# A change to a kernel

A Trainium2 kernel in raw Bass. Each change is traced through the code before it is run; then its result is given, and at the end why.

## The inputs

From the reference program:

~~~python
kernel_name = 'mk_lm_tower_d2_tok_ids256_r4_55a10f'
~~~

The reference program's inputs, by name, type and shape:

~~~text
x: int32 [8, 1024]
L0_tok_emb1: float32 [128, 64]
L0_tok_emb2: float32 [128, 64]
L0_tok_W: float32 [64, 128]
L0_tok_b: float32 [64]
L0_ffn_W1: float32 [64, 256]
L0_ffn_b1: float32 [256]
L0_ffn_Wg: float32 [256, 8]
L0_ffn_bg: float32 [8]
L0_ffn_Wd: float32 [8, 256, 64]
L0_ffn_bd: float32 [8, 64]
L1_attn_w1: float32 [128, 64]
L1_attn_b1: float32 [128]
L1_attn_wd: float32 [128, 1, 5]
L1_attn_bd: float32 [128]
L1_attn_gamma: float32 [128]
L1_attn_beta: float32 [128]
L1_attn_rmean: float32 [128]
L1_attn_rvar: float32 [128]
L1_attn_A: float32 [128]
L1_attn_Bm: float32 [128, 8]
L1_attn_Cm: float32 [128, 8]
L1_attn_Dv: float32 [128]
L1_attn_w2: float32 [64, 128]
L1_attn_b2: float32 [64]
L1_ffn_Wr: float32 [64, 64]
L1_ffn_br: float32 [64]
L1_ffn_W1: float32 [64, 64, 128]
L1_ffn_b1: float32 [64, 128]
L1_ffn_W2: float32 [64, 128, 64]
L1_ffn_b2: float32 [64, 64]
~~~

## The kernel

This version passes the check below. Parts that the changes do not touch are left out, as marked.

~~~python
from contextlib import ExitStack
import concourse.bass as bass
from concourse import mybir
ALU = mybir.AluOpType
ACT = mybir.ActivationFunctionType
AX = mybir.AxisListType.X
F32 = mybir.dt.float32
BF16 = mybir.dt.bfloat16
F16 = mybir.dt.float16
I32 = mybir.dt.int32
U32 = mybir.dt.uint32
P = 128
D = 64
SEQS, SEQ = 8, 1024
T = SEQ // P
HALVES = 2
PAIRS = SEQS // 2 // HALVES
TH = SEQS * T // HALVES
VOCAB = 128
HID = 256
CH = HID // P
E8 = 8
TAPS = 5
STATE = 8
EX = 64
HID2 = 128
TOP = 2
# ... lines 28 to 30 left out
GROUP = 4
GROUPS = BLOCKS // GROUP
SLOTS = BLOCKS * P
W65 = D + 1
PARTS = 3
# ... lines 36 to 38 left out
def lm_tower(nc, a, out):
    ctx = ExitStack()
    with ctx:
        def sb(name, shape, dt=F32):
            return ctx.enter_context(nc.sbuf_tensor(name, shape, dt))
        def sem(name):
            return ctx.enter_context(nc.semaphore(name))
# ... lines 46 to 48 left out
        table_parts = sb("table_parts", [VOCAB, 3, 2, D], BF16)
        ffn_w1 = sb("ffn_w1", [P, PARTS, HID], BF16)
        ffn_b1 = sb("ffn_b1", [P, CH])
        ffn_wg = sb("ffn_wg", [P, CH, E8])
        ffn_bg = sb("ffn_bg", [P, E8])
        ffn_wd = sb("ffn_wd", [P, CH, E8, D])
        ffn_bd = sb("ffn_bd", [T * E8, T, D])
        ssm_w1t = sb("ssm_w1t", [P, PARTS, P], BF16)
        ssm_col = sb("ssm_col", [P, 8])
        ssm_taps = sb("ssm_taps", [P, TAPS])
        ssm_bc = sb("ssm_bc", [P, 2, STATE])
        ssm_bn = sb("ssm_bn", [P, 6])
        ssm_w2bc = sb("ssm_w2bc", [P, D])
        ssm_w2d = sb("ssm_w2d", [P, D])
        ssm_b2 = sb("ssm_b2", [P, D])
        moe_wr = sb("moe_wr", [P, PARTS, EX], BF16)
        moe_br = sb("moe_br", [P, EX])
# ... lines 66 to 68 left out
        ident = sb("ident", [P, P])
        ident16 = sb("ident16", [P, P], F16)
        before = sb("before", [P, P], BF16)
# ... lines 72 to 74 left out
        rank_e8 = sb("rank_e8", [P, E8])
        idx_all = sb("idx_all", [P, 2, TH * P], BF16)
        h_all = sb("h_all", [P, HALVES * TH, D])
        xn_all = sb("xn_all", [P, HALVES * TH, 2 * D], F16)
        top_val = sb("top_val", [P, HALVES * TH, TOP])
        top_idx = sb("top_idx", [P, HALVES * TH, TOP])
        hots = sb("hots", [P, 2, 2, SEQ], BF16)
        hot = [hots[:, s, :, :] for s in range(2)]
        h = [sb(f"h{s}", [P, T, D]) for s in range(2)]
        xca = sb("xca", [P, EX * (TH + 1) // 2])
        xc, acc = (xca[:, k * T * D:(k + 1) * T * D].rearrange("p (t d) -> p t d", d=D) for k in range(2))
        seg_keep = xca[:, :].bitcast(BF16).rearrange("p (e t) -> p e t", e=EX)
        stat = sb("stat", [P, 6, T])
        stat_i = sb("stat_i", [P, T], I32)
        xn = [sb(f"xn{s}", [P, T, W65]) for s in range(2)]
        xs = [sb(f"xs{s}", [P, T, 4, D], F16) for s in range(2)]
        xt = [sb(f"xt{s}", [P, SEQ], F16) for s in range(2)]
# ... lines 92 to 98 stand in the diff
        fd = [sb(f"fd{s}", [P, T, E8]) for s in range(2)]
        fe = [sb(f"fe{s}", [P, T, E8]) for s in range(2)]
        selt = [sb(f"selt{s}", [T * E8, P]) for s in range(2)]
        pad = TAPS // 2
        up = sb("up", [P, 2, EX * (TH + 1) // 2])
        gst = sb("gst", [P, 2, EX * (TH + 1) // 2])
# ... lines 105 to 110 stand in the diff
            used[0] += cols
            return v if dt == F32 else v.bitcast(dt)
        emb, emb_t, tok_w = early(VOCAB, 2 * D), early(2 * D, VOCAB), early(D, 2 * D)
        tok_b, tok_wt, ssm_w2 = early(P, D), early(2 * D, D), early(D, P)
        ssm_w1 = early(P, 2 * D)
        table = early(VOCAB, 2 * D).rearrange("p (k d) -> p k d", k=2)
        ids = early(SEQS * T, P, I32)
        used[0] = EX * (TH + 1) // 2
# ... lines 119 to 126 left out
        yconv = [ht[:, s, 0, :] for s in range(2)]
        ysilu = [ht[:, s, 1, :] for s in range(2)]
# ... lines 129 to 151 left out
        wide = [ctx.enter_context(nc.psum_tensor(f"wide{i}", [P, 512], F32)) for i in range(4)]
        trp = [ctx.enter_context(nc.psum_tensor(f"trp{i}", [P, 512], F32)) for i in range(2)]
        outp = [ctx.enter_context(nc.psum_tensor(f"outp{i}", [P, 512], F32)) for i in range(2)]
# ... lines 155 to 174 left out
        hot_ready, xn_ready, ctx_done = sem("hot_ready"), sem("xn_ready"), sem("ctx_done")
        fd_ready, selp_ready, d_done = sem("fd_ready"), sem("selp_ready"), sem("d_done")
        conv_done, scan_done = sem("conv_done"), sem("scan_done")
        tok_mm, tr_ready, s_ready, pv_done = sem("tok_mm"), sem("tr_ready"), sem("s_ready"), sem("pv_done")
        h_ready, flog_ready, d_ready = sem("h_ready"), sem("flog_ready"), sem("d_ready")
        selt_mm, bd_ready, u_ready = sem("selt_mm"), sem("bd_ready"), sem("u_ready")
        mout_ready, rlog_ready = sem("mout_ready"), sem("rlog_ready")
        tanh_done, xt_ready, exp_done = sem("tanh_done"), sem("xt_ready"), sem("exp_done")
        gelu_done, fexp_done, selt_done = sem("gelu_done"), sem("fexp_done"), sem("selt_done")
        silu1_done, silu2_done, xn_saved = sem("silu1_done"), sem("silu2_done"), sem("xn_saved")
# ... lines 185 to 194 left out
        w1_loaded, w1_split, b2_loaded, split_step = sem("w1_loaded"), sem("w1_split"), sem("b2_loaded"), sem("split_step")
        out_ready, out_stored = sem("out_ready"), sem("out_stored")
        N_SETUP_LOADS = 27
        LN = ("attention", "experts8", "ssm", "router")
        TR = 2 * (3 + len(LN) - 1)
# ... lines 200 to 207 stand in the diff
            return row(v).to_broadcast([n, v.shape[0]])
        class Group:
            def __init__(self, i, n):
                self.i, self.n = i, n
# ... lines 212 to 215 left out
        def experts(eng, half, g):
            at = slice(g.n, g.n + 1) if g.i is None else bass.ds(g.i * 2 + g.n, 1)
# ... lines 218 to 236 left out
        def alone(eng):
            eng.sem_inc(waits_passed, 1)
# ... lines 239 to 326 left out
        def _(pool):
# ... lines 328 to 344 left out
            pool.tensor_tensor(ssm_bn[:, 5:6], ssm_bn[:, 4:5], ssm_bn[:, 3:4], ALU.pow).then_inc(bn_rstd, 1)
            at = 0
            for c in range(EX // STAGE_E):
                pool.wait_ge(w1_loaded, 32 * (c + 1))
                for part in range(PARTS):
# ... lines 350 to 352 left out
                    pool.wait_ge(split_step, at)
                    if part < PARTS - 1:
                        pool.tensor_tensor(moe_w1f, moe_w1f, dst, ALU.subtract).then_inc(split_step, 1)
                        at += 1
                        pool.wait_ge(split_step, at)
                pool.sem_inc(w1_split, 1)
            for half in range(HALVES):
                pool.wait_ge(rows_ready, half + 1)
                pool.wait_ge(xn_saved, 2 * PAIRS * (half + 1))
                if half == 0:
                    pool.wait_ge(zero_stored, 16 * HALVES * (SLOTS * D // P // (TH * D)))
                for t in range(TH):
                    for k in range(TOP):
                        pool.indirect_dma_start(
                            out=xs_dram[half][:, :],
                            out_offset=bass.IndirectOffsetOnAxis(ap=rows[half][:, k, t:t + 1], axis=0),
                            in_=xn_all[:, half * TH + t, :], in_offset=None).then_inc(scattered[half], 16)
            for half in range(HALVES):
                if half == 0:
                    pool.wait_ge(scattered[1], 16 * TOP * TH)
# ... lines 373 to 381 left out
        def _(act):
            act.wait_ge(setup_t, 5)
            act.activation(emb_t[:, :], trp[0][:, 0:P], ACT.Copy).then_inc(setup_c, 1)
            act.activation(tok_wt[:, :], trp[0][:, P:P + D], ACT.Copy).then_inc(setup_c, 1)
            act.activation(ssm_w1f, trp[0][:, 2 * P:3 * P], ACT.Copy).then_inc(setup_c, 1)
            act.activation(moe_b1[:, :], trp[0][:, 3 * P:3 * P + EX], ACT.Copy).then_inc(setup_c, 1)
            act.wait_ge(w_loaded, 16 * N_SETUP_LOADS)
            act.activation(ssm_bn[:, 2:3], ssm_col[:, 6:7], ACT.Exp).then_inc(decay_ready, 1)
            def evacuate(it, half, stage, s):
                for k, dst in enumerate((xt, xt_high, xt_low) if stage == 0 else (xt,)):
# ... lines 392 to 435 stand in the diff
                with act.Fori(0, PAIRS) as it:
                    main(it, half)
                for k in range(4):
                    act.wait_ge(cnt_mm, 4 * half + k + 1)
                    bank = (trp + outp)[k]
                    act.activation(cnt[:, 16 * k:16 * (k + 1), 1:TH + 1],
                                   bank[:, :].rearrange("p (e t) -> p e t", t=TH), ACT.Copy).then_inc(cnt_ready, 1)
                act.wait_ge(gdiff_ready, half + 1)
                act.activation(gates[:, half * TH:(half + 1) * TH, 2], gates[:, half * TH:(half + 1) * TH, 2],
                               ACT.Exp).then_inc(gexp_done, 1)
            for half in range(HALVES):
                def turned(g):
                    u = parity(g)
                    act.wait_ge(xbt_mm, g + (half * GROUPS + 1))
                    act.activation(xbt[:, u, :], trp[u][:, 0:GROUP * P // 2].bitcast(F16), ACT.Copy).then_inc(xbt_ready, 1)
                def hidden(g):
# ... lines 452 to 454 left out
                    for j, e in enumerate(es):
                        last = act.activation(hbt[:, u, j * P:(j + 1) * P], wide[u][:, j * P:(j + 1) * P], ACT.Relu,
                                              bias=moe_b1[:, bass.ds(e, 1)])
                    last.then_inc(hb_ready, 1)
                pipeline(act, turned, hidden)
        @block.tensor
        def _(pe):
            pe.wait_ge(consts, 9)
            pe.wait_ge(w_loaded, 16 * N_SETUP_LOADS)
            pe.transpose(trp[0][:, 0:P], emb[:, :], ident[:, :]).then_inc(setup_t, 1)
            pe.transpose(trp[0][:, P:P + D], tok_w[:, :], ident[0:D, 0:D]).then_inc(setup_t, 1)
            pe.transpose(trp[0][:, 2 * P:3 * P], ssm_w1[:, :], ident[:, :]).then_inc(setup_t, 1)
            pe.transpose(trp[1][:, 0:D], ssm_w2[:, :], ident[0:D, 0:D]).then_inc(setup_t, 1)
            pe.transpose(trp[0][:, 3 * P:3 * P + EX], moe_b1r, ident[0:EX, 0:EX]).then_inc(setup_t, 1)
            pe.wait_ge(setup_c, 2)
            for k in range(2):
                pe.matmul(outp[k][:, 0:D], emb_t[k * D:(k + 1) * D, :], tok_wt[k * D:(k + 1) * D, :],
                          start=True, stop=True).then_inc(table_mm, 1)
            pe.wait_ge(table_ready, 1)
            pe.wait_ge(setup_c, 4)
# ... lines 475 to 481 stand in the diff
                        pe.wait_ge(xt_ready, count(it, half, TR, n - 1))
                    alone(pe)
                    for t in range(T):
                        first = (1, 0, 2)[k]
                        rows_ = xs[s][:, t, first:first + 2, :].rearrange("p k d -> p (k d)")
                        last = pe.transpose(trp[n % 2][:, :].bitcast(F16)[:, t * P:(t + 1) * P], rows_, ident16[:, :])
                    last.then_inc(tr_ready, 1)
            def xt_there(it, half, stage, s):
                pe.wait_ge(xt_ready, count(it, half, TR, tr_index(stage, s) + (3 if stage == 0 else 1)))
            def by_parts(out_, weights, moving, weights_move=False):
                for part in range(PARTS):
                    w = weights(part)
# ... lines 494 to 592 stand in the diff
                pe.wait_ge(picks_ready, half + 1)
                for k in range(4):
                    pe.matmul((trp + outp)[k][:, :], ones[:, :],
                              picks[:, :, 16 * k:16 * (k + 1)].rearrange("p t e -> p e t"),
                              start=True, stop=True).then_inc(cnt_mm, 1)
                for k in range(4):
                    pe.matmul(wide[k][:, :], before[:, :], picks[:, 8 * k:8 * (k + 1), :].rearrange("p t e -> p (t e)"),
                              start=True, stop=True).then_inc(place_mm, 1)
                pe.wait_ge(eb_ready, half + 1)
                pe.matmul(outp[0][0:1, 0:BLOCKS], eb[:, :], ident[:, 0:BLOCKS], start=True, stop=True).then_inc(expert_mm, 1)
            pe.wait_ge(expert_ready, HALVES)
            pe.wait_ge(moe_loaded, 16)
            pe.wait_ge(w1_split, EX // STAGE_E)
            even_group = pe.alloc_register("even_group")
            odd_group = [None]
            for half in range(HALVES):
                before_ = half * GROUPS
                def turn(g):
# ... lines 611 to 616 left out
                    for j in range(GROUP):
                        last = pe.transpose(trp[u][:, 0:GROUP * P // 2].bitcast(F16)[:, j * P:(j + 1) * P], xb[:, u, j, :], ident16[:, :])
                    last.then_inc(xbt_mm, 1)
                def up_projection(g):
# ... lines 621 to 631 left out
                    last.then_inc(hb_mm, 1)
# ... lines 633 to 643 left out
        def _(dve):
            at = [0]
            base = [None]
            def step(ins):
                at[0] += 1
                ins.then_inc(dve_step, 1)
                dve.wait_ge(dve_step, at[0] if base[0] is None else base[0] + at[0])
# ... lines 651 to 692 left out
            dve.sem_inc(table_ready, 1)
# ... lines 694 to 701 left out
            dve.sem_inc(setup_done, 2)
            def bc(ap, shape):
                return ap.to_broadcast(shape)
            SH = [P, T, D]
            def layernorm(src, s):
                alone(dve)
                step(dve.tensor_reduce(stat[:, 0, :], src, AX, ALU.add))
                step(dve.tensor_scalar(stat[:, 0, :], stat[:, 0, :], 1.0 / D, None, ALU.mult))
                step(dve.tensor_tensor(xc[:, :, :], src, bc(stat[:, 0, :].unsqueeze(2), SH), ALU.subtract))
                step(dve.tensor_tensor(xn[s][:, :, 0:D], xc[:, :, :], xc[:, :, :], ALU.mult))
                step(dve.tensor_reduce(stat[:, 1, :], xn[s][:, :, 0:D], AX, ALU.add))
                step(dve.tensor_scalar(stat[:, 1, :], stat[:, 1, :], 1.0 / D, LN_EPS, ALU.mult, ALU.add))
                step(dve.tensor_scalar(stat_i[:, :], stat[:, 1, :].bitcast(I32), 1, None, ALU.arith_shift_right))
                step(dve.tensor_scalar(stat[:, 2, :].bitcast(I32), stat_i[:, :], -1.0, float(RSQRT_SEED), ALU.mult, ALU.add))
                for _ in range(3):
                    step(dve.scalar_tensor_tensor(stat[:, 3, :], stat[:, 2, :], -0.5, stat[:, 2, :], ALU.mult, ALU.mult))
                    step(dve.tensor_tensor(stat[:, 3, :], stat[:, 3, :], stat[:, 1, :], ALU.mult))
                    step(dve.scalar_tensor_tensor(stat[:, 2, :], stat[:, 3, :], 1.5, stat[:, 2, :], ALU.add, ALU.mult))
                step(dve.tensor_tensor(xn[s][:, :, 0:D], xc[:, :, :], bc(stat[:, 2, :].unsqueeze(2), SH), ALU.mult))
            def split(stage, s):
                step(dve.tensor_copy(xs[s][:, :, 1, :], xn[s][:, :, 0:D]))
                step(dve.tensor_tensor(xs[s][:, :, 2, :], xn[s][:, :, 0:D], xs[s][:, :, 1, :], ALU.subtract))
                if stage == 0:
# ... lines 725 to 730 stand in the diff
                    dve.sem_inc(hot_ready, 1)
                for s in range(2):
# ... lines 733 to 805 stand in the diff
                if half == 1:
                    dve.wait_ge(w1_split, EX // STAGE_E)
                for s in range(2):
                    step(dve.memset(up[:, s, 0:pad], 0.0))
                    step(dve.memset(up[:, s, pad + SEQ:2 * pad + SEQ], 0.0))
                looped(PAIRS, DVE_MAIN, lambda it, half=half: main(it, half))
                tiles = slice(half * TH, (half + 1) * TH)
                OH = [P, TH, EX]
                for k in range(TOP):
# ... lines 815 to 817 left out
                dve.sem_inc(picks_ready, 1)
                step(dve.tensor_tensor(gates[:, tiles, 2], top_val[:, tiles, 1], top_val[:, tiles, 0], ALU.subtract))
                dve.sem_inc(gdiff_ready, 1)
# ... lines 821 to 833 left out
                dve.sem_inc(eb_ready, 1)
# ... lines 835 to 849 left out
                dve.sem_inc(rows_ready, 1)
# ... lines 851 to 860 left out
                dve.sem_inc(expert_ready, 1)
            for u in range(2):
                dve.sem_inc(yb_stored[u], 16)
                dve.sem_inc(yb_ready, 1)
            dve.wait_ge(b2_loaded, 16)
            for half in range(HALVES):
                def results(g):
# ... lines 868 to 871 left out
                    for j, e in enumerate(es):
                        last = dve.tensor_tensor(yb[:, u, j, :], outp[u][:, j * D:(j + 1) * D],
                                                 moe_b2[:, bass.ds(e, 1), :].rearrange("p a n -> p (a n)"), ALU.add)
                    last.then_inc(yb_ready, 1)
                pipeline(dve, results)
            for g in range(SEQS):
                half, t0 = g * T // TH, g * T % TH
                tiles = slice(g * T, (g + 1) * T)
                dve.wait_ge(gathered[g], 16 * TOP * T)
                for k in range(TOP):
                    y = yg[half][:, k, t0:t0 + T, :]
# ... lines 883 to 889 stand in the diff
    from concourse import mybir as _mybir
    from concourse.bass_utils import run_bass_kernel_spmd as _run
    nc = _bacc.Bacc("TRN2", target_bir_lowering=False, num_devices=1)
    arrays, handles = {}, {}
# ... lines 894 to 897 left out
    result = nc.dram_tensor("out_0", (SEQS, SEQ, D), F32, kind="ExternalOutput").ap()
# ... lines 899 to 901 left out
~~~

## The check

Each version is built for the chip and then run in the instruction-level simulator with its race detector on. The run must end, and the outputs must be finite and agree with the reference within bounds. A version can fail by a data race, a semaphore race, a deadlock, NaN or inf, wrong values, a read of memory that it has not written, or a refusal by the build. The simulator fills memory that was never written with NaN and refuses most reads of bytes that still belong to an earlier tile.

## Change 1, to the kernel above

~~~diff
--- before.py
+++ after.py
@@ -92,7 +92,6 @@
         xt_high, xt_low = ([hots[:, s, k, :].bitcast(F16) for s in range(2)] for k in range(2))
         ering = sb("ering", [P, 4, 512])
         ht = sb("ht", [P, 2, CH, SEQ])
-        dtmp = ering[:, 0:2, :].rearrange("p a (e d) -> p a e d", d=D)
         gate = sb("gate", [P, 8, T, E8])
         gate1 = sb("gate1", [P, 4, T])
         selp = [sb(f"selp{s}", [P, T, E8]) for s in range(2)]
@@ -105,6 +104,7 @@
         lg = [up[:, s, pad:pad + T * EX].rearrange("p (t e) -> p t e", e=EX) for s in range(2)]
         v8 = [sb(f"v8{s}", [P, T, 8]) for s in range(2)]
         i8 = [sb(f"i8{s}", [P, T, 8], U32) for s in range(2)]
+        dtmp = [gst[:, s, 0:SEQ].rearrange("p (a e d) -> p a e d", a=2, d=D) for s in range(2)]
         used = [0]
         def early(rows_, cols, dt=F32):
             v = gst[0:rows_, used[0] // (EX * (TH + 1) // 2), used[0] % (EX * (TH + 1) // 2):][:, 0:cols]
@@ -200,8 +200,11 @@
         SJ = 2 * 2 * T
         def count(it, half, n, k):
             return it * n + (half * PAIRS * n + k)
+        ORDER = ((0, 0), (0, 1), (1, 0), (2, 0), (1, 1), (2, 1), (3, 0), (3, 1))
+        HALF = T // 2
         def tr_index(stage, s):
-            return 3 * s if stage == 0 else 6 + 2 * (stage - 1) + s
+            at = ORDER.index((stage, s))
+            return 3 * at if at < 2 else at + 4
         def row(v):
             return v.rearrange("(a n) -> a n", a=1)
         def bcast_rows(v, n):
@@ -392,44 +395,66 @@
                     n = tr_index(stage, s) + k
                     act.wait_ge(tr_ready, count(it, half, TR, n + 1))
                     act.activation(dst[s][:, :], trp[n % 2][:, :].bitcast(F16), ACT.Copy).then_inc(xt_ready, 1)
+            def tanh(it, half, s):
+                act.wait_ge(tok_mm, count(it, half, 2, s + 1))
+                act.activation(h[s][:, :, :].rearrange("p t d -> p (t d)"), outp[s][:, :], ACT.Tanh).then_inc(tanh_done, 1)
+            def exponentials(it, half, s, first, last):
+                for j in range(s * 2 * T + first, s * 2 * T + last):
+                    act.wait_ge(s_ready, count(it, half, SJ, j + 1))
+                    if j >= 4:
+                        act.wait_ge(pv_done, count(it, half, SJ, j - 3))
+                    act.activation(ering[:, j % 4, :], wide[j % 4][:, :], ACT.Exp, scale=D ** -0.5).then_inc(exp_done, 1)
+            def gelu(it, half, s):
+                for c in range(CH):
+                    for g in range(2):
+                        q = (s * CH + c) * 2 + g
+                        act.wait_ge(h_ready, count(it, half, 8, q + 1))
+                        act.activation(ht[:, s, c, g * 512:(g + 1) * 512], wide[q % 4][:, :], ACT.Gelu,
+                                       bias=ffn_b1[:, c:c + 1]).then_inc(gelu_done, 1)
+            def gate_exp(it, half, s):
+                act.wait_ge(fd_ready, count(it, half, 2, s + 1))
+                act.activation(fe[s][:, :, :], fd[s][:, :, :], ACT.Exp).then_inc(fexp_done, 1)
+            def selection(it, half, s):
+                act.wait_ge(selt_mm, count(it, half, 2, s + 1))
+                act.activation(selt[s][:, :], outp[s][0:T * E8, 64:64 + P], ACT.Copy).then_inc(selt_done, 1)
+            def silu1(it, half, s):
+                for g in range(2):
+                    act.wait_ge(u_ready, count(it, half, 4, s * 2 + g + 1))
+                    act.activation(up[:, s, pad + g * 512:pad + (g + 1) * 512], wide[s * 2 + g][:, :], ACT.Silu,
+                                   bias=ssm_col[:, 0:1]).then_inc(silu1_done, 1)
+            def silu2(it, half, s):
+                act.wait_ge(conv_done, count(it, half, 2, s + 1))
+                act.activation(ysilu[s], yconv[s], ACT.Silu, bias=ssm_bn[:, 1:2], scale=ssm_bn[:, 0:1]).then_inc(silu2_done, 1)
+            def save_rows(it, half, s):
+                act.activation(xn_all[:, bass.ds((it * 2 + (half * 2 * PAIRS + s)) * T, T), :], xs[s][:, :, 1:3, :].rearrange("p t k d -> p t (k d)"),
+                               ACT.Copy).then_inc(xn_saved, 1)
             def main(it, half):
-                for s in range(2):
-                    act.wait_ge(tok_mm, count(it, half, 2, s + 1))
-                    act.activation(h[s][:, :, :].rearrange("p t d -> p (t d)"), outp[s][:, :], ACT.Tanh).then_inc(tanh_done, 1)
-                for s in range(2):
-                    evacuate(it, half, 0, s)
-                    for i in range(2 * T):
-                        j = s * 2 * T + i
-                        act.wait_ge(s_ready, count(it, half, SJ, j + 1))
-                        if j >= 4:
-                            act.wait_ge(pv_done, count(it, half, SJ, j - 3))
-                        act.activation(ering[:, j % 4, :], wide[j % 4][:, :], ACT.Exp, scale=D ** -0.5).then_inc(exp_done, 1)
-                for s in range(2):
-                    evacuate(it, half, 1, s)
-                    for c in range(CH):
-                        for g in range(2):
-                            q = (s * CH + c) * 2 + g
-                            act.wait_ge(h_ready, count(it, half, 8, q + 1))
-                            act.activation(ht[:, s, c, g * 512:(g + 1) * 512], wide[q % 4][:, :], ACT.Gelu,
-                                           bias=ffn_b1[:, c:c + 1]).then_inc(gelu_done, 1)
-                for s in range(2):
-                    act.wait_ge(fd_ready, count(it, half, 2, s + 1))
-                    act.activation(fe[s][:, :, :], fd[s][:, :, :], ACT.Exp).then_inc(fexp_done, 1)
-                    act.wait_ge(selt_mm, count(it, half, 2, s + 1))
-                    act.activation(selt[s][:, :], outp[s][0:T * E8, 64:64 + P], ACT.Copy).then_inc(selt_done, 1)
-                for s in range(2):
-                    evacuate(it, half, 2, s)
-                    for g in range(2):
-                        act.wait_ge(u_ready, count(it, half, 4, s * 2 + g + 1))
-                        act.activation(up[:, s, pad + g * 512:pad + (g + 1) * 512], wide[s * 2 + g][:, :], ACT.Silu,
-                                       bias=ssm_col[:, 0:1]).then_inc(silu1_done, 1)
-                for s in range(2):
-                    act.wait_ge(conv_done, count(it, half, 2, s + 1))
-                    act.activation(ysilu[s], yconv[s], ACT.Silu, bias=ssm_bn[:, 1:2], scale=ssm_bn[:, 0:1]).then_inc(silu2_done, 1)
-                for s in range(2):
-                    evacuate(it, half, 3, s)
-                    act.activation(xn_all[:, bass.ds((it * 2 + (half * 2 * PAIRS + s)) * T, T), :], xs[s][:, :, 1:3, :].rearrange("p t k d -> p t (k d)"),
-                                   ACT.Copy).then_inc(xn_saved, 1)
+                tanh(it, half, 0)
+                tanh(it, half, 1)
+                evacuate(it, half, 0, 0)
+                exponentials(it, half, 0, 0, 2 * T)
+                evacuate(it, half, 0, 1)
+                evacuate(it, half, 1, 0)
+                gelu(it, half, 0)
+                exponentials(it, half, 1, 0, 2)
+                gate_exp(it, half, 0)
+                exponentials(it, half, 1, 2, T)
+                selection(it, half, 0)
+                exponentials(it, half, 1, T, 2 * T)
+                evacuate(it, half, 2, 0)
+                silu1(it, half, 0)
+                evacuate(it, half, 1, 1)
+                gelu(it, half, 1)
+                gate_exp(it, half, 1)
+                silu2(it, half, 0)
+                selection(it, half, 1)
+                evacuate(it, half, 2, 1)
+                silu1(it, half, 1)
+                evacuate(it, half, 3, 0)
+                save_rows(it, half, 0)
+                silu2(it, half, 1)
+                evacuate(it, half, 3, 1)
+                save_rows(it, half, 1)
             act.wait_ge(setup_done, 1)
             act.wait_ge(bd_loaded, 16 * (2 * CH + T))
             for half in range(HALVES):
@@ -475,7 +500,7 @@
             pe.wait_ge(setup_done, 1)
             pe.wait_ge(bd_loaded, 16 * (2 * CH + T))
             def transposes(it, half, stage, s):
-                pe.wait_ge(xn_ready, count(it, half, 8, stage * 2 + s + 1))
+                pe.wait_ge(xn_ready, count(it, half, 8, ORDER.index((stage, s)) + 1))
                 for k in range(3 if stage == 0 else 1):
                     n = tr_index(stage, s) + k
                     if n >= 2:
@@ -494,99 +519,122 @@
                     last = pe.matmul(out_, moving if weights_move else w, w if weights_move else moving,
                                      start=(part == 0), stop=(part == PARTS - 1))
                 return last
+            def embedding(it, half, s):
+                pe.wait_ge(hot_ready, count(it, half, 2, s + 1))
+                for t in range(T):
+                    for k in range(2):
+                        for part in range(3):
+                            last = pe.matmul(outp[s][:, t * D:(t + 1) * D], hot[s][:, k, t * P:(t + 1) * P],
+                                             table_parts[:, part, k, :], start=(k + part == 0), stop=(k + part == 3))
+                last.then_inc(tok_mm, 1)
+            def scores(it, half, s, i):
+                j = s * 2 * T + i
+                if j >= 4:
+                    pe.wait_ge(exp_done, count(it, half, SJ, j - 3))
+                m, g = i % T, i // T
+                pe.matmul(wide[j % 4][:, :], xt[s][:, m * P:(m + 1) * P], xt_high[s][:, g * 512:(g + 1) * 512],
+                          start=True, stop=False)
+                pe.matmul(wide[j % 4][:, :], xt[s][:, m * P:(m + 1) * P], xt_low[s][:, g * 512:(g + 1) * 512],
+                          start=False, stop=True).then_inc(s_ready, 1)
+            def weighted(it, half, s, i):
+                j = s * 2 * T + i
+                m, g = i % T, i // T
+                pe.wait_ge(exp_done, count(it, half, SJ, j + 1))
+                if m == 0 and g == 1:
+                    pe.wait_ge(ctx_done, count(it, half, 4, s * 2 + 1))
+                for n in range(4):
+                    last = pe.matmul(outp[s][:, n * W65:(n + 1) * W65], ering[:, j % 4, n * P:(n + 1) * P],
+                                     xn[s][:, m, :], start=(m == 0 and n == 0), stop=(m == T - 1),
+                                     skip_group_check=True)
+                last.then_inc(pv_done, 1)
+            def attention(it, half, s, between):
+                lag = 2
+                for i in range(2 * T + lag):
+                    if i < 2 * T:
+                        scores(it, half, s, i)
+                    if i >= lag:
+                        weighted(it, half, s, i - lag)
+                        between(i - lag)
+            def hidden_layer(it, half, s):
+                transposes(it, half, 1, s)
+                xt_there(it, half, 1, s)
+                if s == 1:
+                    pe.wait_ge(silu1_done, count(it, half, 4, 2))
+                for c in range(CH):
+                    for g in range(2):
+                        q = (s * CH + c) * 2 + g
+                        by_parts(wide[q % 4][:, :], lambda part: ffn_w1[:, part, c * P:(c + 1) * P],
+                                 xt[s][:, g * 512:(g + 1) * 512]).then_inc(h_ready, 1)
+                pe.wait_ge(gelu_done, count(it, half, 8, 4 * (s + 1)))
+                for t in range(T):
+                    for c in range(CH):
+                        last = pe.matmul(outp[s][:, t * E8:(t + 1) * E8], ht[:, s, c, t * P:(t + 1) * P],
+                                         ffn_wg[:, c, :], start=(c == 0), stop=(c == CH - 1))
+                last.then_inc(flog_ready, 1)
+            def expert_layer(it, half, s, t):
+                if t >= 2:
+                    pe.wait_ge(d_done, count(it, half, 2 * T, s * T + t - 1))
+                for c in range(CH):
+                    last = pe.matmul(trp[t % 2][:, :], ht[:, s, c, t * P:(t + 1) * P],
+                                     ffn_wd[:, c, :, :].rearrange("p e d -> p (e d)"), start=(c == 0), stop=(c == CH - 1))
+                last.then_inc(d_ready, 1)
+            def selection_turned(it, half, s):
+                pe.wait_ge(selp_ready, count(it, half, 2, s + 1))
+                alone(pe)
+                pe.transpose(outp[s][0:T * E8, 64:64 + P], selp[s][:, :, :].rearrange("p t e -> p (t e)"), ident[:, :]).then_inc(selt_mm, 1)
+            def expert_biases(it, half, s):
+                pe.wait_ge(selt_done, count(it, half, 2, s + 1))
+                pe.matmul(outp[s][:, :], selt[s][:, :], ffn_bd[:, :, :].rearrange("p t d -> p (t d)"),
+                          start=True, stop=True).then_inc(bd_ready, 1)
+            def ssm_in(it, half, s):
+                transposes(it, half, 2, s)
+                xt_there(it, half, 2, s)
+                for g in range(2):
+                    by_parts(wide[s * 2 + g][:, :], lambda part: ssm_w1t[:, part, :],
+                             xt[s][:, g * 512:(g + 1) * 512]).then_inc(u_ready, 1)
+            def ssm_out(it, half, s):
+                pe.wait_ge(scan_done, count(it, half, 2, s + 1))
+                for t in range(T):
+                    pe.matmul(outp[s][:, t * D:(t + 1) * D], gst[:, s, t * P:(t + 1) * P], ssm_w2bc[:, :],
+                              start=True, stop=False)
+                    last = pe.matmul(outp[s][:, t * D:(t + 1) * D], ysilu[s][:, t * P:(t + 1) * P], ssm_w2d[:, :],
+                                     start=False, stop=True)
+                last.then_inc(mout_ready, 1)
+            def router(it, half, s):
+                transposes(it, half, 3, s)
+                xt_there(it, half, 3, s)
+                for t in range(T):
+                    last = by_parts(outp[s][:, t * EX:(t + 1) * EX], lambda part: moe_wr[:, part, :],
+                                    xt[s][:, t * P:(t + 1) * P], weights_move=True)
+                last.then_inc(rlog_ready, 1)
             def main(it, half):
-                for s in range(2):
-                    pe.wait_ge(hot_ready, count(it, half, 2, s + 1))
-                    for t in range(T):
-                        for k in range(2):
-                            for part in range(3):
-                                last = pe.matmul(outp[s][:, t * D:(t + 1) * D], hot[s][:, k, t * P:(t + 1) * P],
-                                                 table_parts[:, part, k, :], start=(k + part == 0), stop=(k + part == 3))
-                    last.then_inc(tok_mm, 1)
-                for s in range(2):
-                    transposes(it, half, 0, s)
-                    xt_there(it, half, 0, s)
-                    def scores(i):
-                        j = s * 2 * T + i
-                        if j >= 4:
-                            pe.wait_ge(exp_done, count(it, half, SJ, j - 3))
-                        m, g = i % T, i // T
-                        pe.matmul(wide[j % 4][:, :], xt[s][:, m * P:(m + 1) * P], xt_high[s][:, g * 512:(g + 1) * 512],
-                                  start=True, stop=False)
-                        pe.matmul(wide[j % 4][:, :], xt[s][:, m * P:(m + 1) * P], xt_low[s][:, g * 512:(g + 1) * 512],
-                                  start=False, stop=True).then_inc(s_ready, 1)
-                    def weighted(i):
-                        j = s * 2 * T + i
-                        m, g = i % T, i // T
-                        pe.wait_ge(exp_done, count(it, half, SJ, j + 1))
-                        if m == 0 and g == 1:
-                            pe.wait_ge(ctx_done, count(it, half, 4, s * 2 + 1))
-                        for n in range(4):
-                            last = pe.matmul(outp[s][:, n * W65:(n + 1) * W65], ering[:, j % 4, n * P:(n + 1) * P],
-                                             xn[s][:, m, :], start=(m == 0 and n == 0), stop=(m == T - 1),
-                                             skip_group_check=True)
-                        last.then_inc(pv_done, 1)
-                    lag = 2
-                    for i in range(2 * T + lag):
-                        if i < 2 * T:
-                            scores(i)
-                        if i >= lag:
-                            weighted(i - lag)
-                for s in range(2):
-                    transposes(it, half, 1, s)
-                    xt_there(it, half, 1, s)
-                    for c in range(CH):
-                        for g in range(2):
-                            q = (s * CH + c) * 2 + g
-                            if q >= 4:
-                                pe.wait_ge(gelu_done, count(it, half, 8, q - 3))
-                            by_parts(wide[q % 4][:, :], lambda part: ffn_w1[:, part, c * P:(c + 1) * P],
-                                     xt[s][:, g * 512:(g + 1) * 512]).then_inc(h_ready, 1)
-                pe.wait_ge(gelu_done, count(it, half, 8, 8))
-                for s in range(2):
-                    for t in range(T):
-                        for c in range(CH):
-                            last = pe.matmul(outp[s][:, t * E8:(t + 1) * E8], ht[:, s, c, t * P:(t + 1) * P],
-                                             ffn_wg[:, c, :], start=(c == 0), stop=(c == CH - 1))
-                    last.then_inc(flog_ready, 1)
-                for s in range(2):
-                    for t in range(T):
-                        q = s * T + t
-                        if q >= 4:
-                            pe.wait_ge(d_done, count(it, half, 2 * T, q - 3))
-                        for c in range(CH):
-                            last = pe.matmul(wide[q % 4][:, :], ht[:, s, c, t * P:(t + 1) * P],
-                                             ffn_wd[:, c, :, :].rearrange("p e d -> p (e d)"), start=(c == 0), stop=(c == CH - 1))
-                        last.then_inc(d_ready, 1)
-                    pe.wait_ge(selp_ready, count(it, half, 2, s + 1))
-                    alone(pe)
-                    pe.transpose(outp[s][0:T * E8, 64:64 + P], selp[s][:, :, :].rearrange("p t e -> p (t e)"), ident[:, :]).then_inc(selt_mm, 1)
-                    pe.wait_ge(selt_done, count(it, half, 2, s + 1))
-                    pe.matmul(outp[s][:, :], selt[s][:, :], ffn_bd[:, :, :].rearrange("p t d -> p (t d)"),
-                              start=True, stop=True).then_inc(bd_ready, 1)
-                for s in range(2):
-                    transposes(it, half, 2, s)
-                    xt_there(it, half, 2, s)
-                    if s == 0:
-                        pe.wait_ge(d_done, count(it, half, 2 * T, 2 * T))
-                    for g in range(2):
-                        by_parts(wide[s * 2 + g][:, :], lambda part: ssm_w1t[:, part, :],
-                                 xt[s][:, g * 512:(g + 1) * 512]).then_inc(u_ready, 1)
-                for s in range(2):
-                    pe.wait_ge(scan_done, count(it, half, 2, s + 1))
-                    for t in range(T):
-                        pe.matmul(outp[s][:, t * D:(t + 1) * D], gst[:, s, t * P:(t + 1) * P], ssm_w2bc[:, :],
-                                  start=True, stop=False)
-                        last = pe.matmul(outp[s][:, t * D:(t + 1) * D], ysilu[s][:, t * P:(t + 1) * P], ssm_w2d[:, :],
-                                         start=False, stop=True)
-                    last.then_inc(mout_ready, 1)
-                for s in range(2):
-                    transposes(it, half, 3, s)
-                    xt_there(it, half, 3, s)
-                    for t in range(T):
-                        last = by_parts(outp[s][:, t * EX:(t + 1) * EX], lambda part: moe_wr[:, part, :],
-                                        xt[s][:, t * P:(t + 1) * P], weights_move=True)
-                    last.then_inc(rlog_ready, 1)
+                embedding(it, half, 0)
+                embedding(it, half, 1)
+                transposes(it, half, 0, 0)
+                xt_there(it, half, 0, 0)
+                attention(it, half, 0, lambda i: None)
+                transposes(it, half, 0, 1)
+                hidden_layer(it, half, 0)
+                xt_there(it, half, 0, 1)
+                def beside(i):
+                    if i % 2 == 1:
+                        expert_layer(it, half, 0, i // 2)
+                    if i == T:
+                        selection_turned(it, half, 0)
+                    if i == T + 2:
+                        expert_biases(it, half, 0)
+                attention(it, half, 1, beside)
+                ssm_in(it, half, 0)
+                hidden_layer(it, half, 1)
+                for t in range(T):
+                    expert_layer(it, half, 1, t)
+                selection_turned(it, half, 1)
+                expert_biases(it, half, 1)
+                ssm_out(it, half, 0)
+                ssm_in(it, half, 1)
+                router(it, half, 0)
+                ssm_out(it, half, 1)
+                router(it, half, 1)
             for half in range(HALVES):
                 with pe.Fori(0, PAIRS) as it:
                     main(it, half)
@@ -725,6 +773,75 @@
                     step(dve.tensor_copy(xs[s][:, :, 0, :], xs[s][:, :, 1, :]))
                     step(dve.tensor_copy(xs[s][:, :, 3, :], xs[s][:, :, 2, :]))
                 dve.sem_inc(xn_ready, 1)
+            def context(it, half, s, g):
+                dve.wait_ge(pv_done, count(it, half, SJ, s * 2 * T + (g + 1) * T))
+                o = outp[s][:, 0:4 * W65].rearrange("p (t d) -> p t d", d=W65)
+                step(dve.reciprocal(stat[:, 4, 0:4], o[:, :, D]))
+                step(dve.tensor_tensor(xc[:, 0:4, :], o[:, :, 0:D], bc(stat[:, 4, 0:4].unsqueeze(2), [P, 4, D]), ALU.mult))
+                dve.sem_inc(ctx_done, 1)
+                step(dve.tensor_tensor(h[s][:, 4 * g:4 * g + 4, :], h[s][:, 4 * g:4 * g + 4, :], xc[:, 0:4, :], ALU.add))
+            G = [P, T, E8]
+            def expert_gate(it, half, s):
+                dve.wait_ge(flog_ready, count(it, half, 2, s + 1))
+                lo = outp[s][:, 0:T * E8].rearrange("p (t e) -> p t e", e=E8)
+                step(dve.tensor_tensor(gate[:, 0, :, :], lo, bc(ffn_bg[:, :].unsqueeze(1), G), ALU.add))
+                step(dve.tensor_reduce(gate1[:, 0, :], gate[:, 0, :, :], AX, ALU.max))
+                step(dve.tensor_tensor(fd[s][:, :, :], gate[:, 0, :, :], bc(gate1[:, 0, :].unsqueeze(2), G), ALU.subtract))
+                dve.sem_inc(fd_ready, 1)
+                step(dve.tensor_scalar(gate[:, 1, :, :], fd[s][:, :, :], 0.0, None, ALU.is_equal))
+                step(dve.tensor_tensor(gate[:, 1, :, :], gate[:, 1, :, :], bc(rank_e8[:, :].unsqueeze(1), G), ALU.mult))
+                step(dve.tensor_reduce(gate1[:, 1, :], gate[:, 1, :, :], AX, ALU.max))
+                step(dve.tensor_tensor(gate[:, 2, :, :], gate[:, 1, :, :], bc(gate1[:, 1, :].unsqueeze(2), G), ALU.is_equal))
+                dve.wait_ge(fexp_done, count(it, half, 2, s + 1))
+                step(dve.tensor_reduce(gate1[:, 2, :], fe[s][:, :, :], AX, ALU.add))
+                step(dve.reciprocal(gate1[:, 3, :], gate1[:, 2, :]))
+                step(dve.tensor_tensor(selp[s][:, :, :], gate[:, 2, :, :], bc(gate1[:, 3, :].unsqueeze(2), G), ALU.mult))
+                dve.sem_inc(selp_ready, 1)
+            def select(it, half, s, tiles):
+                for t in tiles:
+                    dve.wait_ge(d_ready, count(it, half, 2 * T, s * T + t + 1))
+                    step(dve.tensor_tensor(dtmp[s][:, t % 2, :, :], trp[t % 2][:, :].rearrange("p (e d) -> p e d", d=D),
+                                           bc(selp[s][:, t, :].unsqueeze(2), [P, E8, D]), ALU.mult))
+                    dve.sem_inc(d_done, 1)
+                    step(dve.tensor_reduce(acc[:, t, :], dtmp[s][:, t % 2, :, :].rearrange("p e d -> p d e"), AX, ALU.add))
+            def add_experts(it, half, s):
+                step(dve.tensor_tensor(h[s][:, :, :], h[s][:, :, :], acc[:, :, :], ALU.add))
+                dve.wait_ge(bd_ready, count(it, half, 2, s + 1))
+                step(dve.tensor_tensor(h[s][:, :, :], outp[s][:, :].rearrange("p (t d) -> p t d", d=D), h[s][:, :, :], ALU.add))
+            def convolution(it, half, s):
+                dve.wait_ge(silu1_done, count(it, half, 4, 2 * s + 2))
+                step(dve.tensor_scalar(yconv[s], up[:, s, 0:SEQ], ssm_taps[:, 0:1], None, ALU.mult))
+                for k in range(1, TAPS):
+                    step(dve.scalar_tensor_tensor(yconv[s], up[:, s, k:k + SEQ], ssm_taps[:, k:k + 1], yconv[s], ALU.mult, ALU.add))
+                dve.sem_inc(conv_done, 1)
+            def scan(it, half, s):
+                dve.wait_ge(silu2_done, count(it, half, 2, s + 1))
+                step(dve.tensor_tensor_scan(gst[:, s, 0:SEQ], bc(ssm_bn[:, 2:3], [P, SEQ]), ysilu[s], 0.0, ALU.mult, ALU.add))
+                dve.sem_inc(scan_done, 1)
+            def stream_tiles(it, half, s):
+                return bass.ds((it * 2 + (half * 2 * PAIRS + s)) * T, T)
+            def add_ssm(it, half, s):
+                tiles = stream_tiles(it, half, s)
+                dve.wait_ge(mout_ready, count(it, half, 2, s + 1))
+                step(dve.tensor_tensor(h[s][:, :, :], outp[s][:, :].rearrange("p (t d) -> p t d", d=D), h[s][:, :, :], ALU.add))
+                step(dve.tensor_tensor(h_all[:, tiles, :], h[s][:, :, :], bc(ssm_b2[:, :].unsqueeze(1), SH), ALU.add))
+                layernorm(h_all[:, tiles, :], s)
+                split(3, s)
+            def top_two(it, half, s):
+                tiles = stream_tiles(it, half, s)
+                dve.wait_ge(rlog_ready, count(it, half, 2, s + 1))
+                step(dve.tensor_tensor(lg[s][:, :, :], outp[s][:, :].rearrange("p (t e) -> p t e", e=EX),
+                                       bc(moe_br[:, :].unsqueeze(1), [P, T, EX]), ALU.add))
+                alone(dve)
+                for t in range(T):
+                    last = dve.max(v8[s][:, t, :], lg[s][:, t, :])
+                step(last)
+                alone(dve)
+                for t in range(T):
+                    last = dve.max_index(i8[s][:, t, :], v8[s][:, t, :], lg[s][:, t, :])
+                step(last)
+                step(dve.tensor_copy(top_val[:, tiles, :], v8[s][:, :, 0:TOP]))
+                step(dve.tensor_copy(top_idx[:, tiles, :], i8[s][:, :, 0:TOP]))
             def main(it, half):
                 for s in range(2):
                     step(dve.tensor_scalar(hot[s][:, :, :], idx_all[:, :, bass.ds((it * 2 + s) * SEQ, SEQ)], iota_p[:, 0:1], None, ALU.is_equal))
@@ -733,73 +850,34 @@
                     dve.wait_ge(tanh_done, count(it, half, 2, s + 1))
                     layernorm(h[s][:, :, :], s)
                     split(0, s)
-                for s in range(2):
-                    for g in range(2):
-                        dve.wait_ge(pv_done, count(it, half, SJ, s * 2 * T + (g + 1) * T))
-                        o = outp[s][:, 0:4 * W65].rearrange("p (t d) -> p t d", d=W65)
-                        step(dve.reciprocal(stat[:, 4, 0:4], o[:, :, D]))
-                        step(dve.tensor_tensor(acc[:, 0:4, :], o[:, :, 0:D], bc(stat[:, 4, 0:4].unsqueeze(2), [P, 4, D]), ALU.mult))
-                        dve.sem_inc(ctx_done, 1)
-                        step(dve.tensor_tensor(h[s][:, 4 * g:4 * g + 4, :], h[s][:, 4 * g:4 * g + 4, :], acc[:, 0:4, :], ALU.add))
-                    layernorm(h[s][:, :, :], s)
-                    split(1, s)
-                G = [P, T, E8]
-                for s in range(2):
-                    dve.wait_ge(flog_ready, count(it, half, 2, s + 1))
-                    lo = outp[s][:, 0:T * E8].rearrange("p (t e) -> p t e", e=E8)
-                    step(dve.tensor_tensor(gate[:, 0, :, :], lo, bc(ffn_bg[:, :].unsqueeze(1), G), ALU.add))
-                    step(dve.tensor_reduce(gate1[:, 0, :], gate[:, 0, :, :], AX, ALU.max))
-                    step(dve.tensor_tensor(fd[s][:, :, :], gate[:, 0, :, :], bc(gate1[:, 0, :].unsqueeze(2), G), ALU.subtract))
-                    dve.sem_inc(fd_ready, 1)
-                    step(dve.tensor_scalar(gate[:, 1, :, :], fd[s][:, :, :], 0.0, None, ALU.is_equal))
-                    step(dve.tensor_tensor(gate[:, 1, :, :], gate[:, 1, :, :], bc(rank_e8[:, :].unsqueeze(1), G), ALU.mult))
-                    step(dve.tensor_reduce(gate1[:, 1, :], gate[:, 1, :, :], AX, ALU.max))
-                    step(dve.tensor_tensor(gate[:, 2, :, :], gate[:, 1, :, :], bc(gate1[:, 1, :].unsqueeze(2), G), ALU.is_equal))
-                    dve.wait_ge(fexp_done, count(it, half, 2, s + 1))
-                    step(dve.tensor_reduce(gate1[:, 2, :], fe[s][:, :, :], AX, ALU.add))
-                    step(dve.reciprocal(gate1[:, 3, :], gate1[:, 2, :]))
-                    step(dve.tensor_tensor(selp[s][:, :, :], gate[:, 2, :, :], bc(gate1[:, 3, :].unsqueeze(2), G), ALU.mult))
-                    dve.sem_inc(selp_ready, 1)
-                    for t in range(T):
-                        dve.wait_ge(d_ready, count(it, half, 2 * T, s * T + t + 1))
-                        step(dve.tensor_tensor(dtmp[:, t % 2, :, :], wide[t % 4][:, :].rearrange("p (e d) -> p e d", d=D),
-                                               bc(selp[s][:, t, :].unsqueeze(2), [P, E8, D]), ALU.mult))
-                        dve.sem_inc(d_done, 1)
-                        step(dve.tensor_reduce(acc[:, t, :], dtmp[:, t % 2, :, :].rearrange("p e d -> p d e"), AX, ALU.add))
-                    step(dve.tensor_tensor(h[s][:, :, :], h[s][:, :, :], acc[:, :, :], ALU.add))
-                    dve.wait_ge(bd_ready, count(it, half, 2, s + 1))
-                    step(dve.tensor_tensor(h[s][:, :, :], outp[s][:, :].rearrange("p (t d) -> p t d", d=D), h[s][:, :, :], ALU.add))
-                    layernorm(h[s][:, :, :], s)
-                    split(2, s)
-                for s in range(2):
-                    dve.wait_ge(silu1_done, count(it, half, 4, 2 * s + 2))
-                    step(dve.tensor_scalar(yconv[s], up[:, s, 0:SEQ], ssm_taps[:, 0:1], None, ALU.mult))
-                    for k in range(1, TAPS):
-                        step(dve.scalar_tensor_tensor(yconv[s], up[:, s, k:k + SEQ], ssm_taps[:, k:k + 1], yconv[s], ALU.mult, ALU.add))
-                    dve.sem_inc(conv_done, 1)
-                for s in range(2):
-                    dve.wait_ge(silu2_done, count(it, half, 2, s + 1))
-                    step(dve.tensor_tensor_scan(gst[:, s, 0:SEQ], bc(ssm_bn[:, 2:3], [P, SEQ]), ysilu[s], 0.0, ALU.mult, ALU.add))
-                    dve.sem_inc(scan_done, 1)
-                for s in range(2):
-                    tiles = bass.ds((it * 2 + (half * 2 * PAIRS + s)) * T, T)
-                    dve.wait_ge(mout_ready, count(it, half, 2, s + 1))
-                    step(dve.tensor_tensor(h[s][:, :, :], outp[s][:, :].rearrange("p (t d) -> p t d", d=D), h[s][:, :, :], ALU.add))
-                    step(dve.tensor_tensor(h_all[:, tiles, :], h[s][:, :, :], bc(ssm_b2[:, :].unsqueeze(1), SH), ALU.add))
-                    layernorm(h_all[:, tiles, :], s)
-                    split(3, s)
-                for s in range(2):
-                    tiles = bass.ds((it * 2 + (half * 2 * PAIRS + s)) * T, T)
-                    dve.wait_ge(rlog_ready, count(it, half, 2, s + 1))
-                    step(dve.tensor_tensor(lg[s][:, :, :], outp[s][:, :].rearrange("p (t e) -> p t e", e=EX),
-                                           bc(moe_br[:, :].unsqueeze(1), [P, T, EX]), ALU.add))
-                    for t in range(T):
-                        alone(dve)
-                        step(dve.max(v8[s][:, t, :], lg[s][:, t, :]))
-                        alone(dve)
-                        step(dve.max_index(i8[s][:, t, :], v8[s][:, t, :], lg[s][:, t, :]))
-                    step(dve.tensor_copy(top_val[:, tiles, :], v8[s][:, :, 0:TOP]))
-                    step(dve.tensor_copy(top_idx[:, tiles, :], i8[s][:, :, 0:TOP]))
+                for g in range(2):
+                    context(it, half, 0, g)
+                layernorm(h[0][:, :, :], 0)
+                split(1, 0)
+                expert_gate(it, half, 0)
+                select(it, half, 0, range(HALF))
+                context(it, half, 1, 0)
+                select(it, half, 0, range(HALF, T))
+                add_experts(it, half, 0)
+                layernorm(h[0][:, :, :], 0)
+                split(2, 0)
+                context(it, half, 1, 1)
+                layernorm(h[1][:, :, :], 1)
+                split(1, 1)
+                convolution(it, half, 0)
+                expert_gate(it, half, 1)
+                select(it, half, 1, range(HALF))
+                scan(it, half, 0)
+                select(it, half, 1, range(HALF, T))
+                add_experts(it, half, 1)
+                layernorm(h[1][:, :, :], 1)
+                split(2, 1)
+                add_ssm(it, half, 0)
+                convolution(it, half, 1)
+                top_two(it, half, 0)
+                scan(it, half, 1)
+                add_ssm(it, half, 1)
+                top_two(it, half, 1)
             dve.wait_ge(bd_loaded, 16 * (2 * CH + T))
             for half in range(HALVES):
                 dve.wait_ge(idx_loaded, 32 * (half + 1))
@@ -883,7 +961,7 @@
                     step(dve.tensor_tensor(y, y, bc(gates[:, tiles, k].unsqueeze(2), SH), ALU.mult))
                     step(dve.tensor_tensor(h_all[:, tiles, :], h_all[:, tiles, :], y, ALU.add))
                 dve.sem_inc(out_ready, 1)
-DVE_MAIN = 288
+DVE_MAIN = 260
 def kernel(**inputs):
     import numpy as _np
     import concourse.bacc as _bacc
~~~

### Trace

1. The diff, hunk by hunk.
 - `dtmp` leaves `ering[:, 0:2, :]` and becomes `gst[:, s, 0:SEQ]`, one view per stream.
 - `ORDER` is added and `tr_index` is renumbered from it; this drives `trp[n % 2]`, `tr_ready` and `xt_ready`.
 - The ACT `main` is cut into functions and reordered: tanh, exp into `ering`, gelu into `ht`, `fe`, `selt`, `up`, `ysilu`, `xn_all`.
 - PE `transposes` waits on `xn_ready` by `ORDER`.
 - The PE `main` is reordered: expert products move from `wide` to `trp`, and stream 0's experts run inside stream 1's attention through `beside`.
 - The DVE work becomes functions; `context` uses `xc` instead of `acc`; the max and max_index instructions are batched.
 - The DVE `main` is reordered, and `DVE_MAIN` goes from 288 to 260.

2. `dtmp` in `gst`. Is a scan result overwritten before `ssm_out` reads it? DVE runs `select(0)` whole, then `scan(0)` between the two parts of `select(1)`. `scan(0)` writes `gst[:, 0]` and `select(1)` writes `gst[:, 1]`, so the streams stay apart. `scan(1)` follows `select(1)`. The next trip's `select(0)` follows `add_ssm`'s `dve.wait_ge(mout_ready, count(it, half, 2, s + 1))`, which covers the PE's read. The shape also fits: 1024 floats are 2 x 8 x 64. The `early` views share `gst`, and some setup lines are left out. The printed PE transposes of those views precede its expert products, and `select` waits for those products through `d_ready`.

3. `tr_index`. The new values are (0,0)→0..2, (0,1)→3..5, (1,0)→6, (2,0)→7, (1,1)→8, (2,1)→9, (3,0)→10, (3,1)→11, and TR = 12. PE issues the transposes in that order, ACT's `evacuate` calls are in that order, and DVE's splits are 0,0; 0,1; 1,0; 2,0; 1,1; 2,1; 3,0; 3,1. All three agree, so counts and producers line up.

4. `trp` shared with `expert_layer`. Is a bank still unread at t = 0? For stream 0, `xt_there(1,0)` waits for `xt_ready` 7, so n = 5 (`trp[1]`) and n = 6 (`trp[0]`) are evacuated. From t = 2, `d_done` at s*8 + t - 1 releases the bank: t = 2 waits for 1, t = 7 waits for 6. Transpose n = 7 waits for `split(2, 0)`, which follows all of `select(0)`. Stream 1 is alike with n = 7 and n = 8. Closed.

5. `wide`. `hidden_layer(0)` writes banks 0..3 after every exp of stream 0, because `weighted` waited on each. It then waits for `gelu_done` 4 before scores j = 16. `ssm_in(0)` uses banks 0 and 1, and `hidden_layer(1)` waits for `silu1_done` 2 before reusing them. `ssm_in(1)` follows the wait for `gelu_done` 8. Closed.

6. `outp` and `xc`. `outp[0]` takes the gate logits only after `transposes(1,0)` waited for the split that follows `context(0,1)`. `outp[1]` holds the context of stream 1 meanwhile, a separate bank. `context(1,0)` falls inside `select(0)`, whose partial sums are in `acc`; the new context writes `xc[:, 0:4, :]`, the other half of `xca`. The change from `acc` is what keeps those sums.

7. Now the waits of the interleaved part, first trip of half 0, T = 8, SJ = 32. After `exponentials(it, half, 0, 0, 2 * T)`, `exp_done` is 16. ACT then continues:
 - `exponentials(1, 0, 2)`: j = 16, 17, giving `exp_done` 18.
 - `gate_exp(0)`: waits for `fd_ready` 1. PE issued `flog_ready` in `hidden_layer(0)`, before attention 1, so DVE can supply it.
 - `exponentials(1, 2, T)`: j = 18..23, giving `exp_done` 24.
 - `selection(0)`: `act.wait_ge(selt_mm, count(it, half, 2, s + 1))`, that is 1.
 - only then `exponentials(1, T, 2 * T)`, starting at j = 24.

8. PE in `attention(1, beside)`, where each trip issues `scores(i)`, then `weighted(i - 2)`, then `beside(i - 2)`.
 - i = 2: `weighted(0)` waits for `exp_done` 17, met.
 - i = 3: `weighted(1)` waits for 18; `beside(1)` issues `expert_layer` t = 0.
 - i = 7: `beside(5)` issues t = 2, which waits for `d_done` 1. DVE has `fexp_done` from `gate_exp(0)`, so it proceeds.
 - i = 9: scores j = 25 waits for `exp_done` 22; `weighted(7)` waits for 24; both met. `beside(7)` issues t = 3 and needs `d_done` 2, met.
 - i = 10: scores j = 26 waits for `exp_done` 23, met. `weighted(8)` has j = 24 and waits by `pe.wait_ge(exp_done, count(it, half, SJ, j + 1))` for 25.

9. Does anything let `exp_done` reach 25 there? Its increment is in `exponentials`, and the next call stands behind `selection(0)`, which needs `selt_mm` 1. That comes from `selection_turned(0)`, called by `if i == T:` in `beside`. The argument is `i - lag`, so this is `beside(8)`, after `weighted(8)` in the same trip:
 - `weighted(it, half, s, i - lag)`
 - `between(i - lag)`
 PE therefore needs the exp of j = 24 before it can issue the transpose, and ACT needs the transpose before it can issue that exp.

10. Could the transpose pass the blocked matmul on PE? The Trainium skill's TensorE page says its matmuls stay in program order and only weight loads are pulled ahead; a transpose is itself a matmul. Its ScalarE queue is given as strict FIFO, so the exp of j = 24 cannot pass the `selt_mm` wait either. The cycle does not depend on timing. DVE cannot break it: with t = 0..3 selected it reaches `context(1, 0)`, waiting for `pv_done` 24, which is met after `weighted(7)`. It raises `ctx_done` to 3, and then waits for `d_ready` 5 from `expert_layer` t = 4 at `beside(9)`, never reached.

11. Remaining places. `expert_biases(0)` at `beside(10)` lies beyond the stop. The `ht` reuse by `convolution(0)` follows all of `d_ready` for stream 0. `save_rows` reads `xs` before the next trip's `tanh`, which precedes the next split. `top_two` batches eight `max` instructions with one `step` after the last; `max_index` then follows a wait for that last completion on the strict FIFO VectorE queue. Its steps fall from 16 to 2 per stream, so 288 - 28 = 260, which is `DVE_MAIN`.

12. Weighing. Buffers, banks and counts close. The one fault is certain on every schedule and arrives in the first trip: ACT stands at `selt_mm` 1 with `exp_done` at 24, and PE stands at `exp_done` 25 before the instruction that raises `selt_mm`. The forecast is a deadlock.

Verdict before the run: it deadlocks (chance of passing: 3 in 100).

### Result

The version deadlocked.

~~~text
DeadlockException: Deadlock detected!
simulate(): machine quiescent with 7 timeline(s) still parked — deadlock:
  Core 0: ACT waits for PE, PE waits for ACT.
  The program has branches, so an instruction said to be still to come may never run.
  Core 0: ACT is stuck at I-1308 (Activation, kernel.py:419): selt_mm (Sem135) is 0 and must be >= 1. PE I-2654 (Matmult, kernel.py:584) would add 1, but comes 6 instructions after I-2646, where PE is stuck; 3 more instructions would add to it.
  Core 0: PE is stuck at I-2646 (RegisterAlu, just before kernel.py:546): exp_done (Sem142) is 24 and must be >= 25. ACT I-1158 (Activation, kernel.py:406) adds 1 on each pass of its loop, and ACT is stuck in that loop at I-1308; 63 more instructions would add to it.
  Core 0: PL is stuck at I-337 (EventSemaphore, just before kernel.py:369): rows_ready (Sem158) is 0 and must be >= 1. DVE I-6523 (EventSemaphore, just before kernel.py:930) would add 1, but comes 461 instructions after I-5636, where DVE is stuck; 1 more instruction would add to it.
  Core 0: DVE is stuck at I-5636 (TensorTensor, kernel.py:803): d_ready (Sem134) is 4 and must be >= 5. PE I-2564 (Matmult, kernel.py:578) adds 1 on each pass of its loop, and PE is stuck in that loop at I-2646; 31 more instructions would add to it.
  Core 0: SP is stuck at I-121 (DMACopy, kernel.py:290): hot_ready (Sem120) is 2 and must be >= 4. DVE I-5209 (EventSemaphore, just before kernel.py:847) adds 1 on each pass of its loop, and DVE is stuck in that loop at I-5636; 3 more instructions would add to it.
~~~

## Trying a fix

Step 9 names the cycle: ACT at `selt_mm` 0 of 1 and PE at `exp_done` 24 of 25. The slip is `if i == T:`. `selection_turned` must precede `weighted(8)`; `beside(7)` does, matching ACT's split at `T`. No other printed place repeats it.

~~~diff
--- before.py
+++ after.py
@@ -620,5 +620,5 @@
                     if i % 2 == 1:
                         expert_layer(it, half, 0, i // 2)
-                    if i == T:
+                    if i == T - 1:
                         selection_turned(it, half, 0)
                     if i == T + 2:
~~~

At `beside(7)` PE needs only `exp_done` 24 and `selp_ready` 1, which DVE raises before `select`. The transpose then frees ACT for j = 24, whose `pv_done` 21 is met; `context(1, 0)` supplies `ctx_done` 3. No count changes, and `outp[0]` is already read. The later waits close when traced in order. The remaining risk is a race or wrong value in code not reached before, `gst[:, 1]` over left-out setup lines included. Chance of passing: 86 in 100.

The patched version passed the check.

The run confirms that issuing the transpose at `beside(7)` ends the cycle and that no further fault shows in the simulator; the patched version was not run on a chip. It cures the fault and keeps the interleaving: PE's wait for `d_done` 1 at `beside(5)` already implies `selp_ready` 1. "Needs only" leaves out a wait: `expert_layer` t = 3, issued first in `beside(7)`, also waits for `d_done` 2, which step 8 finds met. "Must precede `weighted(8)`" is too strong. By arithmetic, issuing the exp of j = 24 before ACT's `selection(it, half, 0)` would do too.

## Why change 1 failed

The deciding rule is code order: by the Trainium skill's TensorE page, matmuls stay in program order and ScalarE's queue is strict FIFO, so neither engine can pass its blocked wait. Before the change ACT issued every exp of both streams ahead of its `selt_mm` wait, and PE finished both attentions before the transpose. A chip would hang too, since the cycle holds on every schedule.

The trace in hindsight. Steps 7 to 10 decided it, and they hold: the message confirms both waits, and also step 10's DVE position, since products t = 0..3 give `d_ready` 4 and the fifth is at `beside(9)`.

Step 2 left part of the setup unseen, which bears nothing on the deadlock. The deadlock stops the first trip, so that result leaves most of the closures of steps 2 to 6 and 11 untested; the pass of the patched version supports them in the simulator, since it changes only the one bound in `beside`. Step 11's 288 - 28 = 260 recounts correctly.

To carry over. When work is reordered on in-order engines that wait for each other, write out each engine's sequence with any loop's lag included, and check that every wait's producer stands, on its own engine, ahead of anything that needs, directly or through other engines, an instruction behind that wait.
